# A change to a kernel

A Trainium2 kernel in Tile for eight cores. Each change is traced through the code before it is run; then its result is given, and at the end why.

## The inputs

From the reference program:

~~~python
kernel_name = 'mk_recurrent_d2_jaxref_r8_e3ce61'
~~~

The reference program's inputs, by name, type and shape, before any split over the cores:

~~~text
L0_attn_x: bfloat16 [16, 256, 128]
L0_attn_phazor: bfloat16 [128, 2]
L0_attn_phazor_init: bfloat16 [128, 2]
L0_attn_last_conv_re: bfloat16 [128]
L0_attn_last_conv_im: bfloat16 [128]
L0_ffn_router_w: bfloat16 [128, 32]
L0_ffn_w_gate: bfloat16 [32, 128, 96]
L0_ffn_w_up: bfloat16 [32, 128, 96]
L0_ffn_w_down: bfloat16 [32, 96, 128]
L0_ffn_sh_gate: bfloat16 [128, 256]
L0_ffn_sh_up: bfloat16 [128, 256]
L0_ffn_sh_down: bfloat16 [256, 128]
L0_ffn_sh_gate_w: bfloat16 [128, 1]
L1_attn_wq: bfloat16 [128, 128]
L1_attn_bq: bfloat16 [128]
L1_attn_wk: bfloat16 [128, 128]
L1_attn_bk: bfloat16 [128]
L1_attn_wv: bfloat16 [128, 128]
L1_attn_bv: bfloat16 [128]
L1_ffn_w_gate: bfloat16 [8, 128]
L1_ffn_w_fc: bfloat16 [8, 64, 128]
L1_ffn_w_proj: bfloat16 [8, 128, 64]
~~~

## The kernel

This version passes the check below. Lines that stand in the diff are not repeated here, as marked.

~~~python
import concourse.bass as bass
import concourse.tile as tile
from concourse import mybir
F32 = mybir.dt.float32
F16 = mybir.dt.float16
BF16 = mybir.dt.bfloat16
ALU = mybir.AluOpType
ACT = mybir.ActivationFunctionType
AX = mybir.AxisListType
EPS = 1e-5
def input_shard_spec():
    return {"L0_attn_x": (("core_a", "core_b", "hbm"), None, None)}
def bc(ap, shape):
    return ap.broadcast_to(shape)
def kernel(tc, ins, outs):
    nc = tc.nc
# ... lines 17 to 63 stand in the diff
        Y.dma_start(out=wqkv[:, 2, :], in_=ins["L1_attn_wv"][:, :])
        bq = wp.tile([128, 1], BF16, name="bq")
        Y.dma_start(out=bq[:], in_=ins["L1_attn_bq"][:].unsqueeze(1))
        bv = wp.tile([1, 128], BF16, name="bv")
        Y.dma_start(out=bv[:], in_=ins["L1_attn_bv"][:].unsqueeze(0))
        fcn = wp.tile([128, 4, 128], BF16, name="fcn")
        Y.dma_start(out=fcn[:], in_=ins["L1_ffn_w_fc"].flatten_outer_dims().rearrange("(c p) h -> p c h", p=128))
        pjn = wp.tile([128, 8, 64], BF16, name="pjn")
# ... lines 72 to 337 stand in the diff
        cw1T = sp.tile([8, 512], F16, name="cw1T")
# ... lines 339 to 368 stand in the diff
~~~

## The check

Each version is built for the chip and then run in the instruction-level simulator with its race detector on. The run must end, and the outputs must be finite and agree with the reference within bounds. A version can fail by a data race, a semaphore race, a deadlock, NaN or inf, wrong values, a read of memory that it has not written, or a refusal by the build. The simulator fills memory that was never written with NaN and refuses most reads of bytes that still belong to an earlier tile. Tile gives a tile its slot at its first write; tiles of one tag take their slots in the order in which the code first writes them, while other ready work may be reordered; a deadlock over slots is found when the kernel is built.

## Change 1, to the kernel above

~~~diff
--- before.py
+++ after.py
@@ -17,47 +17,56 @@
     out = outs[0][:, :, :]
     ins = {k: v[tuple(slice(None) for _ in v.shape)] for k, v in ins.items()}
     V, S, G, T, Y = nc.vector, nc.scalar, nc.gpsimd, nc.tensor, nc.sync
+    mul, add, sub = ALU.mult, ALU.add, ALU.subtract
     with (
         tc.sbuf_pool(name="w", bufs=1) as wp,
         tc.sbuf_pool(name="work", bufs=1) as sp,
-        tc.sbuf_pool(name="loop", bufs=6) as lp,
+        tc.sbuf_pool(name="loop", bufs=8) as lp,
         tc.psum_pool(name="pg", bufs=2) as pg,
-        tc.psum_pool(name="pu", bufs=2) as pu,
+        tc.psum_pool(name="pu", bufs=3) as pu,
         tc.psum_pool(name="po", bufs=1) as po,
-        tc.psum_pool(name="pm", bufs=3) as pm,
-        tc.tile_pool(name="dr", bufs=1, space=bass.MemoryType.DRAM) as dp,
+        tc.psum_pool(name="pm", bufs=2) as pm,
     ):
         def ps(shape, dt=F32):
             return pm.tile(shape, dt, tag="m", name="m")
-        S.preload_act_table_set("natural_log_exp_and_others")
+        def gtile(shape=(128, 512), dt=F32):
+            return pg.tile(list(shape), dt, tag="g", name="g")
+        def utile(shape=(128, 512), dt=F32):
+            return pu.tile(list(shape), dt, tag="u", name="u")
         x = sp.tile([128, 4, 128], BF16, name="x")
-        xin = ins["L0_attn_x"].flatten_outer_dims()
-        Y.dma_start(out=x[:], in_=xin.rearrange("(j p) d -> p j d", p=128))
+        for b in range(2):
+            Y.dma_start(out=x[:, 2 * b:2 * b + 2, :].rearrange("p s d -> p (s d)"),
+                        in_=ins["L0_attn_x"][b].rearrange("(p s) d -> p (s d)", s=2))
         rw = wp.tile([128, 33], BF16, name="rw")
+        pz = wp.tile([128, 6], BF16, name="pz")
         S.dma_start(out=rw[:, 0:32], in_=ins["L0_ffn_router_w"][:, :])
         S.dma_start(out=rw[:, 32:33], in_=ins["L0_ffn_sh_gate_w"][:, :])
-        pz = wp.tile([128, 6], BF16, name="pz")
-        Y.dma_start(out=pz[:, 0:2], in_=ins["L0_attn_phazor"][:, :])
-        Y.dma_start(out=pz[:, 2:4], in_=ins["L0_attn_phazor_init"][:, :])
-        Y.dma_start(out=pz[:, 4:5], in_=ins["L0_attn_last_conv_re"][:].unsqueeze(1))
-        Y.dma_start(out=pz[:, 5:6], in_=ins["L0_attn_last_conv_im"][:].unsqueeze(1))
+        S.preload_act_table_set("natural_log_exp_and_others")
+        idf = wp.tile([128, 128], F32, name="idf")
+        G.memset(idf[:], 0.0)
+        G.affine_select(out=idf[:], in_=idf[:], compare_op=ALU.not_equal, fill=1.0, base=0,
+                        pattern=[[-1, 128]], channel_multiplier=1)
+        G.dma_start(out=pz[:, 0:2], in_=ins["L0_attn_phazor"][:, :])
+        G.dma_start(out=pz[:, 2:4], in_=ins["L0_attn_phazor_init"][:, :])
+        G.dma_start(out=pz[:, 4:5], in_=ins["L0_attn_last_conv_re"][:].unsqueeze(1))
+        G.dma_start(out=pz[:, 5:6], in_=ins["L0_attn_last_conv_im"][:].unsqueeze(1))
         wg = wp.tile([128, 32, 96], BF16, name="wg")
         wu = wp.tile([128, 32, 96], BF16, name="wu")
-        wd = wp.tile([128, 24, 128], BF16, name="wd")
-        wdv = ins["L0_ffn_w_down"].flatten_outer_dims().rearrange("(c p) h -> p c h", p=128)
+        wd = wp.tile([128, 4, 768], BF16, name="wd")
+        wdv = ins["L0_ffn_w_down"].flatten_outer_dims()
         wgv = ins["L0_ffn_w_gate"].rearrange("e h i -> h e i")
         wuv = ins["L0_ffn_w_up"].rearrange("e h i -> h e i")
         for q in range(4):
-            Y.dma_start(out=wg[:, 8 * q:8 * q + 8, :], in_=wgv[:, 8 * q:8 * q + 8, :])
-            S.dma_start(out=wu[:, 8 * q:8 * q + 8, :], in_=wuv[:, 8 * q:8 * q + 8, :])
-        Y.dma_start(out=wd[:, 0:12, :], in_=wdv[:, 0:12, :])
-        Y.dma_start(out=wd[:, 12:24, :], in_=wdv[:, 12:24, :])
+            es = slice(8 * q, 8 * q + 8)
+            Y.dma_start(out=wg[:, es, :], in_=wgv[:, es, :])
+            Y.dma_start(out=wu[:, es, :], in_=wuv[:, es, :])
+            Y.dma_start(out=wd[:, q], in_=wdv[768 * q:768 * q + 768, :].rearrange("(p c) h -> p (c h)", c=6))
         shg = wp.tile([128, 256], BF16, name="shg")
         shu = wp.tile([128, 256], BF16, name="shu")
         shd = wp.tile([128, 2, 128], BF16, name="shd")
-        S.dma_start(out=shg[:], in_=ins["L0_ffn_sh_gate"][:, :])
-        S.dma_start(out=shu[:], in_=ins["L0_ffn_sh_up"][:, :])
-        S.dma_start(out=shd[:], in_=ins["L0_ffn_sh_down"].rearrange("(c p) h -> p c h", p=128))
+        Y.dma_start(out=shg[:], in_=ins["L0_ffn_sh_gate"][:, :])
+        Y.dma_start(out=shu[:], in_=ins["L0_ffn_sh_up"][:, :])
+        Y.dma_start(out=shd[:], in_=ins["L0_ffn_sh_down"].rearrange("(c p) h -> p c h", p=128))
         wqkv = wp.tile([128, 3, 128], BF16, name="wqkv")
         Y.dma_start(out=wqkv[:, 0, :], in_=ins["L1_attn_wq"][:, :])
         Y.dma_start(out=wqkv[:, 1, :], in_=ins["L1_attn_wk"][:, :])
@@ -72,266 +81,343 @@
         Y.dma_start(out=pjn[:], in_=ins["L1_ffn_w_proj"].rearrange("e h i -> h e i"))
         rg1 = wp.tile([8, 128], BF16, name="rg1")
         Y.dma_start(out=rg1[:], in_=ins["L1_ffn_w_gate"][:, :])
-        idf = wp.tile([128, 128], F32, name="idf")
-        G.memset(idf[:], 0.0)
-        G.affine_select(out=idf[:], in_=idf[:], compare_op=ALU.not_equal, fill=1.0, base=0,
-                        pattern=[[-1, 128]], channel_multiplier=1)
-        idb = wp.tile([128, 128], BF16, name="idb")
-        G.tensor_copy(out=idb[:], in_=idf[:])
-        idh = wp.tile([128, 128], F16, name="idh")
-        G.tensor_copy(out=idh[:], in_=idf[:])
         onesb = wp.tile([128, 128], BF16, name="onesb")
         V.memset(onesb[:], 1.0)
+        negc = wp.tile([128, 128], BF16, name="negc")
+        V.memset(negc[:], -1.0 / 128.0)
         epst = wp.tile([128, 1], F32, name="epst")
         V.memset(epst[:], EPS)
-        sel = wp.tile([8, 4, 128], F16, name="sel")
-        G.memset(sel[:], 1.0)
-        G.affine_select(out=sel[:], in_=sel[:], compare_op=ALU.is_ge, fill=0.0, base=0,
-                        pattern=[[128, 4], [1, 128]], channel_multiplier=-64)
-        G.affine_select(out=sel[:], in_=sel[:], compare_op=ALU.is_ge, fill=0.0, base=63,
-                        pattern=[[-128, 4], [-1, 128]], channel_multiplier=64)
-        def layernorm_stats(src, nm):
-            st = sp.tile([128, 4, 6], F32, name="st" + nm)
-            mv = sp.tile([128, 4, 2], F32, name="mv" + nm)
-            rs = sp.tile([128, 4], F32, name="rs" + nm)
-            nm_ = sp.tile([128, 4], F32, name="nm" + nm)
-            for j in range(4):
+        half = wp.tile([128, 1], F32, name="half")
+        V.memset(half[:], -0.5)
+        idb = wp.tile([128, 128], BF16, name="idb")
+        V.tensor_copy(out=idb[:], in_=idf[:])
+        idh = wp.tile([128, 128], F16, name="idh")
+        V.tensor_copy(out=idh[:], in_=idf[:])
+        sel = wp.tile([33, 5, 128], F16, name="sel")
+        V.tensor_copy(out=sel[:, 0:4, :].rearrange("k q (e r) -> k (q e) r", r=16),
+                      in_=bc(idh[0:33, 0:32].unsqueeze(2), [33, 32, 16]))
+        V.tensor_copy(out=sel[:, 4, :], in_=bc(idh[0:33, 32:33], [33, 128]))
+        sel1 = wp.tile([8, 4, 128], F16, name="sel1")
+        V.tensor_scalar(out=sel1[:].rearrange("k c (e i) -> k (c e) i", e=2), in0=bc(idh[0:8, 0:8].unsqueeze(2), [8, 8, 64]),
+                        scalar1=0.5, scalar2=None, op0=mul)
+        p_cs = ps([128, 33])
+        T.matmul(p_cs[:], lhsT=negc[:], rhs=rw[:], start=True, stop=True)
+        rwc = wp.tile([128, 33], F32, name="rwc")
+        rwh = wp.tile([128, 2, 33], F16, name="rwh")
+        V.tensor_tensor(out=rwc[:], in0=p_cs[:], in1=rw[:], op=add)
+        V.tensor_scalar(out=rwc[:, 32:33], in0=rwc[:, 32:33], scalar1=-1.0, scalar2=None, op0=mul)
+        V.tensor_copy(out=rwh[:, 0, :], in_=rwc[:])
+        V.tensor_tensor(out=rwh[:, 1, :], in0=rwc[:], in1=rwh[:, 0, :], op=sub)
+        phf = sp.tile([128, 6], F32, name="phf")
+        G.tensor_copy(out=phf[:], in_=pz[:])
+        sc = sp.tile([128, 8], F32, name="sc")
+        G.tensor_tensor(out=sc[:, 0:2], in0=phf[:, 0:2], in1=phf[:, 0:2], op=mul)
+        G.tensor_tensor(out=sc[:, 2:3], in0=sc[:, 0:1], in1=sc[:, 1:2], op=add)
+        G.tensor_tensor(out=sc[:, 3:4], in0=sc[:, 2:3], in1=half[:], op=ALU.pow)
+        G.tensor_tensor(out=sc[:, 4:5], in0=sc[:, 3:4], in1=sc[:, 3:4], op=mul)
+        G.tensor_tensor(out=sc[:, 4:5], in0=sc[:, 4:5], in1=sc[:, 2:3], op=mul)
+        G.tensor_scalar(out=sc[:, 4:5], in0=sc[:, 4:5], scalar1=-0.5, scalar2=1.5, op0=mul, op1=add)
+        G.tensor_tensor(out=sc[:, 5:6], in0=sc[:, 4:5], in1=sc[:, 3:4], op=mul)
+        X = sp.tile([128, 2, 2, 256], F32, name="X")
+        T1 = sp.tile([128, 2, 2, 128], F32, name="T1")
+        T2 = sp.tile([128, 2, 2, 128], F32, name="T2")
+        G.tensor_tensor(out=X[:, :, 0, 0], in0=phf[:, 0:2], in1=bc(sc[:, 5:6], [128, 2]), op=mul)
+        G.tensor_tensor(out=T1[:, :, 0, 0], in0=X[:, :, 0, 0], in1=bc(phf[:, 2:3], [128, 2]), op=mul)
+        G.tensor_tensor(out=T2[:, :, 0, 0], in0=X[:, :, 0, 0], in1=bc(phf[:, 3:4], [128, 2]), op=mul)
+        G.tensor_tensor(out=X[:, 0, 1, 0:1], in0=T1[:, 0, 0, 0:1], in1=T2[:, 1, 0, 0:1], op=add)
+        G.tensor_tensor(out=X[:, 1, 1, 0:1], in0=T1[:, 1, 0, 0:1], in1=T2[:, 0, 0, 0:1], op=sub)
+        G.tensor_tensor(out=sc[:, 6:7], in0=sc[:, 2:3], in1=sc[:, 5:6], op=mul)
+        G.tensor_scalar(out=phf[:, 5:6], in0=phf[:, 5:6], scalar1=-1.0, scalar2=0.0, op0=mul, op1=add)
+        def level_mul(k, eng):
+            n = 1 << k
+            c, s = X[:, 0, 0, n - 1:n], X[:, 1, 0, n - 1:n]
+            src = X[:, :, :, 0:n].rearrange("p a b t -> p (a b) t")
+            d1 = T1[:, :, :, 0:n].rearrange("p a b t -> p (a b) t")
+            d2 = T2[:, :, :, 0:n].rearrange("p a b t -> p (a b) t")
+            if eng is S:
+                S.mul(out=d1, in_=src, mul=c)
+                S.mul(out=d2, in_=src, mul=s)
+            else:
+                G.tensor_tensor(out=d1, in0=src, in1=bc(c.unsqueeze(2), [128, 4, n]), op=mul)
+                G.tensor_tensor(out=d2, in0=src, in1=bc(s.unsqueeze(2), [128, 4, n]), op=mul)
+        def level_add(k):
+            n = 1 << k
+            G.tensor_tensor(out=X[:, 0, :, n:2 * n], in0=T1[:, 0, :, 0:n], in1=T2[:, 1, :, 0:n], op=sub)
+            G.tensor_tensor(out=X[:, 1, :, n:2 * n], in0=T1[:, 1, :, 0:n], in1=T2[:, 0, :, 0:n], op=add)
+        for k in range(5):
+            level_mul(k, G)
+            level_add(k)
+        def ln_stats(src, st, mv, rs, nm_, js, b):
+            for j in js:
                 V.bn_stats(out=st[:, j, :], in_=src[:, j, :])
-            for j in range(4):
+            for j in js:
                 V.bn_aggr(out=mv[:, j, :], in_=st[:, j, :])
-            S.activation(out=rs[:], in_=mv[:, :, 1], func=ACT.Ln, bias=epst[:])
-            S.activation(out=rs[:], in_=rs[:], func=ACT.Exp, scale=-0.5)
-            V.scalar_tensor_tensor(out=nm_[:], in0=mv[:, :, 0], scalar=-1.0, in1=rs[:], op0=ALU.mult, op1=ALU.mult)
-            return mv, rs, nm_
-        mv0, rs0, nm0 = layernorm_stats(x, "0")
-        xn = sp.tile([128, 4, 128], F16, name="xn")
-        for j in range(4):
-            V.tensor_scalar(out=xn[:, j, :], in0=x[:, j, :], scalar1=rs0[:, j:j + 1], scalar2=nm0[:, j:j + 1],
-                            op0=ALU.mult, op1=ALU.add)
+            a, z = js[0], js[-1] + 1
+            S.activation(out=rs[:, a:z], in_=mv[:, a:z, 1], func=ACT.Ln, bias=epst[:])
+            S.activation(out=rs[:, a:z], in_=rs[:, a:z], func=ACT.Exp, scale=-0.5)
+            V.scalar_tensor_tensor(out=nm_[:, a:z], in0=mv[:, a:z, 0], scalar=-1.0, in1=rs[:, a:z], op0=mul, op1=mul)
         p_xt = ps([128, 4, 128], BF16)
         for j in range(4):
             T.transpose(p_xt[:, j, :], x[:, j, :], idb[:])
         xT = sp.tile([128, 512], BF16, name="xT")
         S.copy(out=xT[:], in_=p_xt[:].rearrange("p j t -> p (j t)"))
-        p_xn = ps([128, 4, 128], F16)
+        st0 = sp.tile([128, 4, 6], F32, name="st0")
+        mv0 = sp.tile([128, 4, 2], F32, name="mv0")
+        rs0 = sp.tile([128, 4], F32, name="rs0")
+        nm0 = sp.tile([128, 4], F32, name="nm0")
+        ln_stats(x, st0, mv0, rs0, nm0, [0, 1, 2, 3], 0)
+        dec = sp.tile([128, 1], F32, name="dec")
+        xn = sp.tile([128, 4, 128], F16, name="xn")
+        for j in range(4):
+            V.tensor_scalar(out=xn[:, j, :], in0=x[:, j, :], scalar1=rs0[:, j:j + 1], scalar2=nm0[:, j:j + 1],
+                            op0=mul, op1=add)
+        p_lg = ps([128, 4, 33])
+        for j in range(4):
+            for k in range(2):
+                T.matmul(p_lg[:, j, :], lhsT=xT[:, 128 * j:128 * j + 128], rhs=rwh[:, k, :],
+                         start=(j == 0 and k == 0), stop=(k == 1), skip_group_check=True)
+        p_xn = utile([128, 4, 128], F16)
+        xnT = sp.tile([128, 512], F16, name="xnT")
         for j in range(4):
             T.transpose(p_xn[:, j, :], xn[:, j, :], idh[:])
-        xnT = sp.tile([128, 512], F16, name="xnT")
-        V.tensor_copy(out=xnT[:], in_=p_xn[:].rearrange("p j t -> p (j t)"))
-        p_lg = ps([128, 5, 33])
-        T.matmul(p_lg[:, 4, :], lhsT=onesb[:], rhs=rw[:], start=True, stop=True, skip_group_check=True)
-        for j in range(4):
-            T.matmul(p_lg[:, j, :], lhsT=xT[:, 128 * j:128 * j + 128], rhs=rw[:], start=False, stop=True, skip_group_check=True)
-        csum = sp.tile([128, 33], F32, name="csum")
-        V.tensor_copy(out=csum[:], in_=p_lg[:, 4, :])
-        lg = sp.tile([128, 4, 33], F32, name="lg")
-        V.tensor_tensor(out=lg[:], in0=bc(csum[:].unsqueeze(1), [128, 4, 33]),
-                        in1=bc(mv0[:, :, 0:1], [128, 4, 33]), op=ALU.mult)
-        V.tensor_tensor(out=lg[:], in0=p_lg[:, 0:4, :], in1=lg[:], op=ALU.subtract)
-        V.tensor_tensor(out=lg[:], in0=lg[:], in1=bc(rs0[:].unsqueeze(2), [128, 4, 33]), op=ALU.mult)
-        V.tensor_scalar(out=lg[:, :, 32:33], in0=lg[:, :, 32:33], scalar1=-1.0, scalar2=80.0, op0=ALU.mult, op1=ALU.min)
-        def topk_softmax(lg, E, k, pe, nm):
-            mx = sp.tile([128, 4, 8], F32, name="mx" + nm)
+        S.copy(out=xnT[:], in_=p_xn[:].rearrange("p j t -> p (j t)"))
+        mx0 = sp.tile([128, 4, 8], F32, name="mx0")
+        for j in range(4):
+            V.max(out=mx0[:, j, :], in_=p_lg[:, j, 0:32])
+        ex = sp.tile([128, 4, 33], F32, name="ex")
+        V.tensor_tensor(out=ex[:, :, 0:32], in0=p_lg[:, :, 0:32], in1=bc(mx0[:, :, 0:1], [128, 4, 32]), op=sub)
+        V.tensor_tensor(out=ex[:, :, 0:32], in0=ex[:, :, 0:32], in1=bc(rs0[:].unsqueeze(2), [128, 4, 32]), op=mul)
+        V.tensor_tensor(out=ex[:, :, 32], in0=p_lg[:, :, 32], in1=rs0[:], op=mul)
+        V.tensor_scalar(out=ex[:, :, 32], in0=ex[:, :, 32], scalar1=80.0, scalar2=None, op0=ALU.min)
+        S.activation(out=ex[:], in_=ex[:], func=ACT.Exp)
+        S.activation(out=dec[:], in_=sc[:, 6:7], func=ACT.Exp, scale=-1.0)
+        mk = sp.tile([128, 4, 32], F32, name="mk")
+        V.tensor_tensor(out=mk[:], in0=p_lg[:, :, 0:32], in1=bc(mx0[:, :, 3:4], [128, 4, 32]), op=ALU.is_ge)
+        cw = sp.tile([128, 4, 33], F16, name="cw")
+        z0 = sp.tile([128, 2, 4], F32, name="z0")
+        cwT = sp.tile([33, 512], F16, name="cwT")
+        cwb = sp.tile([128, 5, 512], F16, name="cwb")
+        def routing2():
+            V.tensor_tensor(out=ex[:, :, 0:32], in0=ex[:, :, 0:32], in1=mk[:], op=mul)
+            V.tensor_reduce(out=z0[:, 0, :], in_=ex[:, :, 0:32], axis=AX.X, op=add)
+            V.tensor_scalar(out=z0[:, 1, :], in0=ex[:, :, 32], scalar1=1.0, scalar2=None, op0=add)
+            V.reciprocal(out=z0[:], in_=z0[:])
+            V.tensor_tensor(out=cw[:, :, 0:32], in0=ex[:, :, 0:32], in1=bc(z0[:, 0, :].unsqueeze(2), [128, 4, 32]), op=mul)
+            V.tensor_copy(out=cw[:, :, 32], in_=z0[:, 1, :])
+            p_cw = ps([33, 4, 128], F16)
             for j in range(4):
-                V.max(out=mx[:, j, :], in_=lg[:, j, 0:E])
-            ex = sp.tile([128, 4, E], F32, name="ex" + nm)
-            V.tensor_tensor(out=ex[:], in0=lg[:, :, 0:E], in1=bc(mx[:, :, 0:1], [128, 4, E]), op=ALU.subtract)
-            S.activation(out=ex[:], in_=ex[:], func=ACT.Exp)
-            mk = sp.tile([128, 4, E], F32, name="mk" + nm)
-            V.tensor_tensor(out=mk[:], in0=lg[:, :, 0:E], in1=bc(mx[:, :, k - 1:k], [128, 4, E]), op=ALU.is_ge)
-            V.tensor_tensor(out=ex[:], in0=ex[:], in1=mk[:], op=ALU.mult)
-            z = sp.tile([128, 4], F32, name="z" + nm)
-            V.tensor_reduce(out=z[:], in_=ex[:], axis=AX.X, op=ALU.add)
-            V.reciprocal(out=z[:], in_=z[:])
-            V.tensor_tensor(out=pe[:, :, 0:E], in0=ex[:], in1=bc(z[:].unsqueeze(2), [128, 4, E]), op=ALU.mult)
-        cw = sp.tile([128, 4, 33], F16, name="cw")
-        topk_softmax(lg, 32, 4, cw, "0")
-        sg = sp.tile([128, 4], F32, name="sg")
-        S.activation(out=sg[:], in_=lg[:, :, 32], func=ACT.Exp)
-        V.tensor_scalar(out=sg[:], in0=sg[:], scalar1=1.0, scalar2=None, op0=ALU.add)
-        V.reciprocal(out=sg[:], in_=sg[:])
-        V.tensor_copy(out=cw[:, :, 32], in_=sg[:])
-        p_cw = ps([33, 4, 128], F16)
-        for j in range(4):
-            T.transpose(p_cw[:, j, :], cw[:, j, :], idh[:])
-        cwT = sp.tile([33, 512], F16, name="cwT")
-        V.tensor_copy(out=cwT[:], in_=p_cw[:].rearrange("p j t -> p (j t)"))
-        cwd = dp.tile([33, 512], F16, name="cwd")
-        Y.dma_start(out=cwd[:], in_=cwT[:])
-        cwb = sp.tile([128, 26, 512], F16, name="cwb")
-        for q in range(2):
-            for (r, c, p0, p1) in [(0, 0, 0, 96), (1, 0, 96, 128), (1, 1, 0, 64), (2, 1, 64, 128), (2, 2, 0, 32), (3, 2, 32, 128)]:
-                n = p1 - p0
-                src = cwd[16 * q + r:16 * q + 16:4, :].unsqueeze(0).broadcast_to([n, 4, 512])
-                Y.dma_start(out=cwb[p0:p1, 12 * q + c:12 * q + 12:3, :], in_=src)
-        Y.dma_start(out=cwb[:, 24, :], in_=cwd[32:33, :].broadcast_to([128, 512]))
-        phf = sp.tile([128, 6], F32, name="phf")
-        G.tensor_copy(out=phf[:], in_=pz[:])
-        sc = sp.tile([128, 8], F32, name="sc")
-        V.tensor_tensor(out=sc[:, 0:2], in0=phf[:, 0:2], in1=phf[:, 0:2], op=ALU.mult)
-        V.tensor_tensor(out=sc[:, 2:3], in0=sc[:, 0:1], in1=sc[:, 1:2], op=ALU.add)
-        S.activation(out=sc[:, 3:4], in_=sc[:, 2:3], func=ACT.Ln)
-        S.activation(out=sc[:, 7:8], in_=sc[:, 3:4], func=ACT.Exp, scale=-0.5)
-        V.scalar_tensor_tensor(out=sc[:, 4:5], in0=sc[:, 7:8], scalar=sc[:, 2:3], in1=sc[:, 7:8], op0=ALU.mult, op1=ALU.mult)
-        V.tensor_scalar(out=sc[:, 4:5], in0=sc[:, 4:5], scalar1=-0.5, scalar2=1.5, op0=ALU.mult, op1=ALU.add)
-        V.tensor_tensor(out=sc[:, 5:6], in0=sc[:, 4:5], in1=sc[:, 7:8], op=ALU.mult)
-        V.tensor_tensor(out=sc[:, 4:5], in0=sc[:, 2:3], in1=sc[:, 5:6], op=ALU.mult)
-        S.activation(out=sc[:, 6:7], in_=sc[:, 4:5], func=ACT.Exp, scale=-1.0)
-        E = sp.tile([128, 2, 256], F32, name="E")
-        V.tensor_scalar(out=E[:, :, 0], in0=phf[:, 0:2], scalar1=sc[:, 5:6], scalar2=None, op0=ALU.mult)
-        rot = sp.tile([128, 8, 2], F32, name="rot")
-        tmpE = sp.tile([128, 2, 256], F32, name="tmpE")
-        for k in range(8):
-            n = 1 << k
-            last = E[:, :, n - 1]
-            G.tensor_scalar(out=rot[:, k, 0:1], in0=E[:, 1, n - 1:n], scalar1=-1.0, scalar2=0.0, op0=ALU.mult, op1=ALU.add)
-            G.tensor_copy(out=rot[:, k, 1:2], in_=E[:, 0, n - 1:n])
-            G.tensor_tensor(out=tmpE[:, :, 0:n], in0=bc(E[:, 1:2, 0:n], [128, 2, n]),
-                            in1=bc(rot[:, k, :].unsqueeze(2), [128, 2, n]), op=ALU.mult)
-            G.tensor_tensor(out=E[:, :, n:2 * n], in0=bc(E[:, 0:1, 0:n], [128, 2, n]),
-                            in1=bc(last.unsqueeze(2), [128, 2, n]), op=ALU.mult)
-            G.tensor_tensor(out=E[:, :, n:2 * n], in0=E[:, :, n:2 * n], in1=tmpE[:, :, 0:n], op=ALU.add)
-        npi = sp.tile([128, 1], F32, name="npi")
-        G.tensor_scalar(out=npi[:], in0=phf[:, 2:3], scalar1=-1.0, scalar2=0.0, op0=ALU.mult, op1=ALU.add)
-        C = sp.tile([128, 2, 256], F32, name="C")
-        tmpC = sp.tile([128, 2, 256], F32, name="tmpC")
-        G.tensor_tensor(out=C[:, 0, :], in0=E[:, 0, :], in1=bc(phf[:, 2:3], [128, 256]), op=ALU.mult)
-        G.tensor_tensor(out=C[:, 1, :], in0=E[:, 1, :], in1=bc(npi[:], [128, 256]), op=ALU.mult)
-        G.tensor_tensor(out=tmpC[:, 0, :], in0=E[:, 1, :], in1=bc(phf[:, 3:4], [128, 256]), op=ALU.mult)
-        G.tensor_tensor(out=tmpC[:, 1, :], in0=E[:, 0, :], in1=bc(phf[:, 3:4], [128, 256]), op=ALU.mult)
-        G.tensor_tensor(out=C[:], in0=C[:], in1=tmpC[:], op=ALU.add)
+                T.transpose(p_cw[:, j, :], cw[:, j, :], idh[:])
+            V.tensor_copy(out=cwT[:], in_=p_cw[:].rearrange("p j t -> p (j t)"))
+        def spread(q, eng):
+            p_b = ps([128, 512])
+            T.matmul(p_b[:], lhsT=sel[:, q, :], rhs=cwT[:], start=True, stop=True)
+            (S.copy if eng is S else V.tensor_copy)(out=cwb[:, q, :], in_=p_b[:])
         ax = sp.tile([128, 2, 2, 256], F32, name="ax")
-        xnT3 = xnT[:].rearrange("p (b t) -> p b t", b=2)
-        for c in range(2):
-            G.tensor_tensor(out=ax[:, c, :, :], in0=xnT3, in1=bc(C[:, c:c + 1, :], [128, 2, 256]), op=ALU.mult)
         gs = sp.tile([128, 2, 2, 256], F32, name="gs")
-        for c in range(2):
-            for b in range(2):
-                V.tensor_tensor_scan(out=gs[:, c, b, :], data0=bc(sc[:, 6:7], [128, 256]), data1=ax[:, c, b, :],
-                                     initial=phf[:, 4 + c:5 + c], op0=ALU.mult, op1=ALU.add)
-        for c in range(2):
-            G.tensor_tensor(out=gs[:, c, :, :], in0=gs[:, c, :, :], in1=bc(E[:, c:c + 1, :], [128, 2, 256]), op=ALU.mult)
         sT = sp.tile([128, 512], F32, name="sT")
-        G.tensor_tensor(out=sT[:], in0=gs[:, 0, :, :].rearrange("p b t -> p (b t)"),
-                        in1=gs[:, 1, :, :].rearrange("p b t -> p (b t)"), op=ALU.subtract)
-        wgf = wg[:].rearrange("p e i -> p (e i)")
-        wuf = wu[:].rearrange("p e i -> p (e i)")
+        def conv_ax():
+            xv = xnT[:].rearrange("d (b s p) -> d b p s", b=2, s=2)
+            for c in range(2):
+                G.tensor_tensor(out=ax[:, c].rearrange("d b (p s) -> d b p s", s=2), in0=xv,
+                                in1=bc(X[:, c, 1:2, :].rearrange("d o (p s) -> d o p s", s=2), [128, 2, 128, 2]), op=mul)
+        def conv_scan(c, b):
+            V.tensor_tensor_scan(out=gs[:, c, b, :], data0=bc(dec[:], [128, 256]), data1=ax[:, c, b, :],
+                                 initial=phf[:, 4 + c:5 + c], op0=mul, op1=add)
+        def conv_post():
+            for c in range(2):
+                G.tensor_tensor(out=ax[:, c], in0=gs[:, c], in1=bc(X[:, c, 0:1, :], [128, 2, 256]), op=mul)
+            G.tensor_tensor(out=sT[:].rearrange("d (b s p) -> d b p s", b=2, s=2),
+                            in0=ax[:, 0].rearrange("d b (p s) -> d b p s", s=2),
+                            in1=ax[:, 1].rearrange("d b (p s) -> d b p s", s=2), op=add)
+        wvT = wp.tile([128, 128], BF16, name="wvT")
+        rgT = wp.tile([128, 8], F32, name="rgT")
+        fcT = wp.tile([128, 512], BF16, name="fcT")
+        pjT = wp.tile([128, 4, 128], BF16, name="pjT")
+        A = wp.tile([128, 128], F16, name="A")
+        cb = wp.tile([128, 1], F32, name="cb")
+        def prep_a():
+            p_w = ps([128, 4, 128], BF16)
+            T.transpose(p_w[:, 0, :], wqkv[:, 2, :], idb[:])
+            T.transpose(p_w[:, 1, 0:8], rg1[:], idb[0:8, 0:8])
+            V.tensor_copy(out=wvT[:], in_=p_w[:, 0, :])
+            V.tensor_copy(out=rgT[:], in_=p_w[:, 1, 0:8])
+        def prep_b():
+            p_a = ps([128, 132])
+            T.matmul(p_a[:, 0:128], lhsT=wqkv[:, 0, :], rhs=wqkv[:, 1, :], start=True, stop=True, skip_group_check=True)
+            T.matmul(p_a[:, 128:129], lhsT=wqkv[:, 1, :], rhs=bq[:], start=False, stop=True, skip_group_check=True)
+            V.tensor_copy(out=A[:], in_=p_a[:, 0:128])
+            V.tensor_copy(out=cb[:], in_=p_a[:, 128:129])
+        def prep_f():
+            p_f = ps([128, 4, 128], BF16)
+            for c in range(4):
+                T.transpose(p_f[:, c, :], fcn[:, c, :], idb[:])
+            S.copy(out=fcT[:], in_=p_f[:].rearrange("p c h -> p (c h)"))
+        def prep_p():
+            p_p = ps([128, 4, 128], BF16)
+            for c in range(4):
+                T.transpose(p_p[:, c, :], pjn[:, 2 * c:2 * c + 2, :].rearrange("p e i -> p (e i)"), idb[:])
+            S.copy(out=pjT[:], in_=p_p[:])
+        NCH = 26
+        COPY_U = {1, 4, 7, 10, 13, 16, 19, 22}
+        POOL_B = {6, 7, 14, 15, 17, 18, 20, 21}
         p_o = po.tile([128, 4, 128], F32, name="p_o")
-        acts = []
-        NCH = 26
+        acts, mids = {}, {}
+        def wslice(w, sh, c):
+            if c >= 24:
+                return sh[:, 128 * (c - 24):128 * (c - 23)]
+            f0 = 768 * (c // 6) + c % 6
+            return w[:].rearrange("h e i -> h (e i)")[:, f0:f0 + 763:6]
+        def up(c):
+            p_g, p_u = gtile(), utile()
+            T.matmul(p_g[:], lhsT=wslice(wg, shg, c), rhs=xnT[:], start=True, stop=True)
+            T.matmul(p_u[:], lhsT=wslice(wu, shu, c), rhs=xnT[:], start=True, stop=True)
+            md = lp.tile([128, 512], F16, tag="md", name="md")
+            if c in COPY_U:
+                si = lp.tile([128, 512], F16, tag="sh", name="sh", bufs=3)
+                S.activation(out=si[:], in_=p_g[:], func=ACT.Silu)
+                uu = lp.tile([128, 512], F16, tag="uu", name="uu", bufs=3)
+                S.copy(out=uu[:], in_=p_u[:])
+                V.tensor_tensor(out=md[:], in0=si[:], in1=uu[:], op=mul)
+            else:
+                si = lp.tile([128, 512], F32, tag="si", name="si", bufs=4)
+                S.activation(out=si[:], in_=p_g[:], func=ACT.Silu)
+                V.tensor_tensor(out=md[:], in0=p_u[:], in1=si[:], op=mul)
+            mids[c] = md
+        def weigh(c):
+            at = lp.tile([128, 512], F16, tag="at", name="at")
+            q = c // 6 if c < 24 else 4
+            (G if c in POOL_B else V).tensor_tensor(out=at[:], in0=mids[c][:], in1=cwb[:, q, :], op=mul)
+            acts[c] = at
         def down(c):
-            wsrc = wd[:, c, :] if c < 24 else shd[:, c - 24, :]
+            if c >= 24:
+                wsrc = shd[:, c - 24, :]
+            else:
+                wsrc = wd[:, c // 6, 128 * (c % 6):128 * (c % 6) + 128]
             for j in range(4):
                 T.matmul(p_o[:, j, :], lhsT=acts[c][:, 128 * j:128 * j + 128], rhs=wsrc,
                          start=(c == 0 and j == 0), stop=(c == NCH - 1), skip_group_check=True)
+        LAGB, LAGD = 1, 4
         for c in range(NCH):
-            lg_ = wgf[:, 128 * c:128 * c + 128] if c < 24 else shg[:, 128 * (c - 24):128 * (c - 23)]
-            lu_ = wuf[:, 128 * c:128 * c + 128] if c < 24 else shu[:, 128 * (c - 24):128 * (c - 23)]
-            p_g = pg.tile([128, 512], F32, tag="g", name="g")
-            p_u = pu.tile([128, 512], F32, tag="u", name="u")
-            T.matmul(p_g[:], lhsT=lg_, rhs=xnT[:], start=True, stop=True)
-            T.matmul(p_u[:], lhsT=lu_, rhs=xnT[:], start=True, stop=True)
-            si = lp.tile([128, 512], F32, tag="si", name="si")
-            S.activation(out=si[:], in_=p_g[:], func=ACT.Silu)
-            pr = lp.tile([128, 512], F16, tag="pr", name="pr")
-            V.tensor_tensor(out=pr[:], in0=p_u[:], in1=si[:], op=ALU.mult)
-            at = lp.tile([128, 512], F16, tag="at", name="at")
-            eng = G if c % 2 else V
-            eng.tensor_tensor(out=at[:], in0=pr[:], in1=cwb[:, min(c, 24), :], op=ALU.mult)
-            acts.append(at)
+            if c == 0:
+                level_mul(5, S)
+                level_add(5)
+            up(c)
+            if c == 0:
+                routing2()
+                level_mul(6, S)
+                level_add(6)
+            if c == 1:
+                spread(0, S)
+            if c == 2:
+                level_mul(7, S)
+                level_add(7)
+                conv_ax()
+            if c in (4, 10, 16, 22):
+                spread((c + 2) // 6, S)
+            if c in (7, 8):
+                for b in range(2):
+                    conv_scan(c - 7, b)
+            if c == 8:
+                conv_post()
+            if c == 13:
+                prep_a()
+            if c == 14:
+                prep_b()
+            if c == 15:
+                prep_f()
+            if c == 17:
+                prep_p()
+            if c >= LAGB:
+                weigh(c - LAGB)
+            if c >= LAGD:
+                down(c - LAGD)
+        for c in range(NCH - LAGB, NCH):
+            weigh(c)
+        p_s = ps([128, 4, 128])
+        for j in range(4):
+            T.transpose(p_s[:, j, :], sT[:, 128 * j:128 * j + 128], idf[:])
+        for c in range(NCH - LAGD, NCH):
             down(c)
-        p_w = ps([128, 4, 128], BF16)
-        T.transpose(p_w[:, 0, :], wqkv[:, 2, :], idb[:])
-        T.transpose(p_w[:, 1, 0:8], rg1[:], idb[0:8, 0:8])
-        wvT = wp.tile([128, 128], BF16, name="wvT")
-        rgT = wp.tile([128, 8], F32, name="rgT")
-        V.tensor_copy(out=wvT[:], in_=p_w[:, 0, :])
-        V.tensor_copy(out=rgT[:], in_=p_w[:, 1, 0:8])
-        p_f = ps([128, 4, 128], BF16)
-        for c in range(4):
-            T.transpose(p_f[:, c, :], fcn[:, c, :], idb[:])
-        fcT = wp.tile([128, 4, 128], BF16, name="fcT")
-        V.tensor_copy(out=fcT[:], in_=p_f[:])
-        p_p = ps([128, 4, 128], BF16)
-        for c in range(4):
-            T.transpose(p_p[:, c, :], pjn[:, 2 * c:2 * c + 2, :].rearrange("p e i -> p (e i)"), idb[:])
-        pjT = wp.tile([128, 4, 128], BF16, name="pjT")
-        V.tensor_copy(out=pjT[:], in_=p_p[:])
-        p_a = ps([128, 132])
-        T.matmul(p_a[:, 0:128], lhsT=wqkv[:, 0, :], rhs=wqkv[:, 1, :], start=True, stop=True)
-        T.matmul(p_a[:, 128:129], lhsT=wqkv[:, 1, :], rhs=bq[:], start=True, stop=True)
-        A = wp.tile([128, 128], F16, name="A")
-        V.tensor_copy(out=A[:], in_=p_a[:, 0:128])
-        cb = wp.tile([128, 1], F32, name="cb")
-        V.tensor_copy(out=cb[:], in_=p_a[:, 128:129])
-        p_s = ps([128, 4, 128])
-        for j in range(4):
-            T.transpose(p_s[:, j, :], sT[:, 128 * j:128 * j + 128], idf[:])
         g0 = sp.tile([128, 4, 128], F32, name="g0")
-        S.activation(out=g0[:], in_=p_o[:], func=ACT.Silu)
         x1 = sp.tile([128, 4, 128], F32, name="x1")
-        V.tensor_tensor(out=x1[:], in0=p_s[:], in1=g0[:], op=ALU.mult)
-        V.tensor_tensor(out=x1[:], in0=x1[:], in1=x[:], op=ALU.add)
-        mv1, rs1, nm1 = layernorm_stats(x1, "1")
+        st1 = sp.tile([128, 4, 6], F32, name="st1")
+        mv1 = sp.tile([128, 4, 2], F32, name="mv1")
+        rs1 = sp.tile([128, 4], F32, name="rs1")
+        nm1 = sp.tile([128, 4], F32, name="nm1")
         xn1 = sp.tile([128, 4, 128], F32, name="xn1")
-        for j in range(4):
-            V.tensor_scalar(out=xn1[:, j, :], in0=x1[:, j, :], scalar1=rs1[:, j:j + 1], scalar2=nm1[:, j:j + 1],
-                            op0=ALU.mult, op1=ALU.add)
-        p_t = ps([128, 4, 128])
-        for j in range(4):
-            T.transpose(p_t[:, j, :], xn1[:, j, :], idf[:])
         x1T = sp.tile([128, 512], F16, name="x1T")
         x1Tf = sp.tile([128, 512], F32, name="x1Tf")
-        S.copy(out=x1T[:], in_=p_t[:].rearrange("p j t -> p (j t)"))
-        V.tensor_copy(out=x1Tf[:], in_=p_t[:].rearrange("p j t -> p (j t)"))
-        p_q = ps([128, 512])
-        T.matmul(p_q[:], lhsT=A[:], rhs=x1T[:], start=True, stop=True)
+        HB = [slice(0, 2), slice(2, 4)]
+        for b in range(2):
+            S.activation(out=g0[:, HB[b], :], in_=p_o[:, HB[b], :], func=ACT.Silu)
+        for b in range(2):
+            V.tensor_tensor(out=x1[:, HB[b], :], in0=p_s[:, HB[b], :], in1=g0[:, HB[b], :], op=mul)
+            V.tensor_tensor(out=x1[:, HB[b], :], in0=x1[:, HB[b], :], in1=x[:, HB[b], :], op=add)
+            for j in (2 * b, 2 * b + 1):
+                V.bn_stats(out=st1[:, j, :], in_=x1[:, j, :])
+                V.bn_aggr(out=mv1[:, j, :], in_=st1[:, j, :])
+            S.activation(out=rs1[:, HB[b]], in_=mv1[:, HB[b], 1], func=ACT.Ln, bias=epst[:])
+            S.activation(out=rs1[:, HB[b]], in_=rs1[:, HB[b]], func=ACT.Exp, scale=-0.5)
+        p_t = gtile([128, 4, 128])
+        for b in range(2):
+            V.scalar_tensor_tensor(out=nm1[:, HB[b]], in0=mv1[:, HB[b], 0], scalar=-1.0, in1=rs1[:, HB[b]], op0=mul, op1=mul)
+            for j in (2 * b, 2 * b + 1):
+                V.tensor_scalar(out=xn1[:, j, :], in0=x1[:, j, :], scalar1=rs1[:, j:j + 1], scalar2=nm1[:, j:j + 1],
+                                op0=mul, op1=add)
+                T.transpose(p_t[:, j, :], xn1[:, j, :], idf[:])
+            hs_ = slice(256 * b, 256 * b + 256)
+            V.tensor_copy(out=x1T[:, hs_], in_=p_t[:, HB[b], :].rearrange("p j t -> p (j t)"))
+            S.copy(out=x1Tf[:, hs_], in_=p_t[:, HB[b], :].rearrange("p j t -> p (j t)"))
         tT = sp.tile([128, 512], F16, name="tT")
-        V.tensor_scalar(out=tT[:], in0=p_q[:], scalar1=cb[:], scalar2=None, op0=ALU.add)
-        p_v = ps([128, 4, 128])
+        p_q = utile()
+        for b in range(2):
+            hs_ = slice(256 * b, 256 * b + 256)
+            T.matmul(p_q[:, hs_], lhsT=A[:], rhs=x1T[:, hs_], start=(b == 0), stop=True, skip_group_check=True)
+            V.tensor_scalar(out=tT[:, hs_], in0=p_q[:, hs_], scalar1=cb[:], scalar2=None, op0=add)
+        p_h, hs = [], []
+        for c in range(4):
+            p_h.append([gtile, utile, utile, gtile][c]())
+            T.matmul(p_h[c][:], lhsT=fcT[:, 128 * c:128 * c + 128], rhs=x1T[:], start=True, stop=True)
+            hh = sp.tile([128, 512], F32, name="hs%d" % c)
+            S.activation(out=hh[:], in_=p_h[c][:], func=ACT.Gelu)
+            hs.append(hh)
+        p_l1 = ps([128, 4, 8])
+        for j in range(4):
+            T.matmul(p_l1[:, j, :], lhsT=x1Tf[:, 128 * j:128 * j + 128], rhs=rgT[:], start=(j == 0), stop=True, skip_group_check=True)
+        isc = float(128 ** -0.5)
+        nmx = sp.tile([128, 4], F32, name="nmx")
+        p_sc = []
+        for b in range(2):
+            p_sc.append(ps([128, 2, 256]) if b == 0 else utile([128, 2, 256]))
+            for j in range(2):
+                q0 = 256 * b + 128 * j
+                T.matmul(p_sc[b][:, j, :], lhsT=tT[:, q0:q0 + 128], rhs=x1T[:, 256 * b:256 * b + 256],
+                         start=(j == 0), stop=True, skip_group_check=True)
+            V.tensor_reduce(out=nmx[:, HB[b]], in_=p_sc[b][:], axis=AX.X, op=ALU.max)
+            V.tensor_scalar(out=nmx[:, HB[b]], in0=nmx[:, HB[b]], scalar1=-isc, scalar2=None, op0=mul)
+        mx1 = sp.tile([128, 4, 8], F32, name="mx1")
+        for j in range(4):
+            V.max(out=mx1[:, j, :], in_=p_l1[:, j, :])
+        ms = sp.tile([128, 4], F32, name="ms")
+        V.tensor_tensor(out=ms[:], in0=mx1[:, :, 0], in1=mx1[:, :, 1], op=add)
+        dd = sp.tile([128, 4, 8], F32, name="dd")
+        V.scalar_tensor_tensor(out=dd[:], in0=p_l1[:], scalar=2.0, in1=bc(ms[:].unsqueeze(2), [128, 4, 8]), op0=mul, op1=sub)
+        S.activation(out=dd[:], in_=dd[:], func=ACT.Tanh, scale=0.5)
+        mk1 = sp.tile([128, 4, 8], F32, name="mk1")
+        V.tensor_tensor(out=mk1[:], in0=p_l1[:], in1=bc(mx1[:, :, 1:2], [128, 4, 8]), op=ALU.is_ge)
+        cw1 = sp.tile([128, 4, 8], F16, name="cw1")
+        V.scalar_tensor_tensor(out=cw1[:], in0=dd[:], scalar=1.0, in1=mk1[:], op0=add, op1=mul)
+        P = sp.tile([128, 4, 256], F16, name="P")
+        Z = sp.tile([128, 4], F32, name="Z")
+        for i in range(4):
+            S.activation(out=P[:, i, :], in_=p_sc[i // 2][:, i % 2, :], func=ACT.Exp, bias=nmx[:, i:i + 1], scale=isc,
+                         accum_out=Z[:, i:i + 1])
+        p_v = gtile([128, 4, 128])
         for j in range(4):
             T.matmul(p_v[:, j, :], lhsT=onesb[0:1, :], rhs=bv[:], start=(j == 0), stop=False, skip_group_check=True)
             T.matmul(p_v[:, j, :], lhsT=x1T[:, 128 * j:128 * j + 128], rhs=wvT[:], start=False, stop=True, skip_group_check=True)
         v = sp.tile([128, 4, 128], F16, name="v")
-        S.copy(out=v[:], in_=p_v[:])
-        isc = float(128 ** -0.5)
-        P = sp.tile([128, 4, 256], F16, name="P")
-        Z = sp.tile([128, 4], F32, name="Z")
-        nmx = sp.tile([128, 4], F32, name="nmx")
-        for b in range(2):
-            p_sc = ps([128, 2, 256])
-            for j in range(2):
-                q0 = 256 * b + 128 * j
-                T.matmul(p_sc[:, j, :], lhsT=tT[:, q0:q0 + 128], rhs=x1T[:, 256 * b:256 * b + 256],
-                         start=True, stop=True, skip_group_check=True)
-            V.tensor_reduce(out=nmx[:, 2 * b:2 * b + 2], in_=p_sc[:], axis=AX.X, op=ALU.max)
-            V.tensor_scalar(out=nmx[:, 2 * b:2 * b + 2], in0=nmx[:, 2 * b:2 * b + 2], scalar1=-isc, scalar2=None, op0=ALU.mult)
-            for j in range(2):
-                i = 2 * b + j
-                S.activation(out=P[:, i, :], in_=p_sc[:, j, :], func=ACT.Exp, bias=nmx[:, i:i + 1], scale=isc,
-                             accum_out=Z[:, i:i + 1])
-        rZ = sp.tile([128, 4], F32, name="rZ")
-        V.reciprocal(out=rZ[:], in_=Z[:])
-        p_pt = ps([128, 4, 2, 128], F16)
-        for i in range(4):
-            for k in range(2):
-                T.transpose(p_pt[:, i, k, :], P[:, i, 128 * k:128 * k + 128], idh[:])
-        PT = sp.tile([128, 4, 2, 128], F16, name="PT")
-        V.tensor_copy(out=PT[:], in_=p_pt[:])
-        p_av = ps([128, 4, 128])
-        for i in range(4):
-            for k in range(2):
-                T.matmul(p_av[:, i, :], lhsT=PT[:, i, k, :], rhs=v[:, 2 * (i // 2) + k, :],
-                         start=(i == 0 and k == 0), stop=(k == 1), skip_group_check=True)
-        s1 = sp.tile([128, 4, 128], F32, name="s1")
-        V.tensor_tensor(out=s1[:], in0=p_av[:], in1=bc(rZ[:].unsqueeze(2), [128, 4, 128]), op=ALU.mult)
-        p_l1 = ps([128, 4, 8])
-        for j in range(4):
-            T.matmul(p_l1[:, j, :], lhsT=x1Tf[:, 128 * j:128 * j + 128], rhs=rgT[:], start=(j == 0), stop=True, skip_group_check=True)
-        lg1 = sp.tile([128, 4, 8], F32, name="lg1")
-        V.tensor_copy(out=lg1[:], in_=p_l1[:])
-        cw1 = sp.tile([128, 4, 8], F16, name="cw1")
-        topk_softmax(lg1, 8, 2, cw1, "1")
+        V.tensor_copy(out=v[:], in_=p_v[:])
         p_c1 = ps([8, 4, 128], F16)
         for j in range(4):
             T.transpose(p_c1[:, j, :], cw1[:, j, :], idh[:])
@@ -339,30 +425,46 @@
         V.tensor_copy(out=cw1T[:], in_=p_c1[:].rearrange("p j t -> p (j t)"))
         p_o1 = po.tile([128, 4, 128], F32, name="p_o")
         for c in range(4):
-            p_h = pg.tile([128, 512], F32, tag="g", name="g")
-            T.matmul(p_h[:], lhsT=fcT[:, c, :], rhs=x1T[:], start=True, stop=True)
-            hs = lp.tile([128, 512], F32, tag="si", name="si")
-            S.activation(out=hs[:], in_=p_h[:], func=ACT.Gelu)
-            p_e = pu.tile([128, 512], F32, tag="u", name="u")
-            T.matmul(p_e[:], lhsT=sel[:, c, :], rhs=cw1T[:], start=True, stop=True)
+            p_e = [utile, utile, gtile, gtile][c]()
+            T.matmul(p_e[:], lhsT=sel1[:, c, :], rhs=cw1T[:], start=True, stop=True)
             ha = lp.tile([128, 512], F16, tag="at", name="at")
-            V.tensor_tensor(out=ha[:], in0=p_e[:], in1=hs[:], op=ALU.mult)
+            V.tensor_tensor(out=ha[:], in0=p_e[:], in1=hs[c][:], op=mul)
             for j in range(4):
                 T.matmul(p_o1[:, j, :], lhsT=ha[:, 128 * j:128 * j + 128], rhs=pjT[:, c, :],
                          start=(c == 0 and j == 0), stop=(c == 3), skip_group_check=True)
+        rZ = sp.tile([128, 4], F32, name="rZ")
+        p_av = gtile([128, 4, 128])
+        PT = sp.tile([128, 4, 2, 128], F16, name="PT")
+        for b in range(2):
+            V.reciprocal(out=rZ[:, HB[b]], in_=Z[:, HB[b]])
+            V.tensor_scalar(out=rZ[:, HB[b]], in0=rZ[:, HB[b]], scalar1=0.5, scalar2=None, op0=mul)
+            p_pt = utile([128, 2, 2, 128], F16)
+            for j in range(2):
+                for k in range(2):
+                    T.transpose(p_pt[:, j, k, :], P[:, 2 * b + j, 128 * k:128 * k + 128], idh[:])
+            V.tensor_copy(out=PT[:, HB[b]], in_=p_pt[:])
+            for j in range(2):
+                for k in range(2):
+                    T.matmul(p_av[:, 2 * b + j, :], lhsT=PT[:, 2 * b + j, k, :], rhs=v[:, 2 * b + k, :],
+                             start=(b == 0 and j == 0 and k == 0), stop=(k == 1), skip_group_check=True)
         th = sp.tile([128, 4, 128], F32, name="th")
         S.activation(out=th[:], in_=p_o1[:], func=ACT.Tanh, scale=0.5)
         hg = sp.tile([128, 4, 128], F32, name="hg")
-        V.scalar_tensor_tensor(out=hg[:], in0=th[:], scalar=1.0, in1=p_o1[:], op0=ALU.add, op1=ALU.mult)
-        V.tensor_tensor(out=hg[:], in0=hg[:], in1=s1[:], op=ALU.mult)
-        mine = sp.tile([128, 512], BF16, name="mine")
-        V.scalar_tensor_tensor(out=mine[:].rearrange("p (j d) -> p j d", j=4), in0=hg[:], scalar=0.5, in1=x1[:],
-                               op0=ALU.mult, op1=ALU.add)
-        every = sp.tile([128, 8, 512], BF16, name="every")
-        with tc.collective(replica_groups=[list(range(8))], shared_outs=[every[:]], sems=1) as cc:
-            (recv,) = cc.sems
-            cc.remote_dma_broadcast_einops(every[:], mine[:], remote_sem=recv, repeat="R p f -> S p R f")
-            cc.wait_inc(recv, 16, acquire=[every[:]])
-        ov = out.flatten_outer_dims().rearrange("(r j p) d -> p r j d", p=128, j=4)
-        for r in range(8):
-            (Y if r % 2 else S).dma_start(out=ov[:, r, :, :], in_=every[:, r, :].rearrange("p (j d) -> p j d", j=4))
+        V.scalar_tensor_tensor(out=hg[:], in0=th[:], scalar=1.0, in1=p_o1[:], op0=add, op1=mul)
+        mine = [sp.tile([128, 256], BF16, name="mine%d" % b) for b in range(2)]
+        every = [sp.tile([128, 8, 256], BF16, name="every%d" % b) for b in range(2)]
+        for b in range(2):
+            V.tensor_tensor(out=hg[:, HB[b], :], in0=p_av[:, HB[b], :], in1=hg[:, HB[b], :], op=mul)
+            for s in range(2):
+                j = 2 * b + s
+                V.scalar_tensor_tensor(out=mine[b][:, 128 * s:128 * s + 128], in0=hg[:, j, :], scalar=rZ[:, j:j + 1],
+                                       in1=x1[:, j, :], op0=mul, op1=add)
+        ov = out.flatten_outer_dims().rearrange("(r b p s) d -> b p r (s d)", p=128, b=2, s=2)
+        with tc.collective(replica_groups=[list(range(8))], shared_outs=[every[0][:], every[1][:]], sems=2) as cc:
+            for b in range(2):
+                cc.remote_dma_broadcast_einops(every[b][:], mine[b][:], remote_sem=cc.sems[b], repeat="R p f -> S p R f")
+            for b in range(2):
+                cc.wait_inc(cc.sems[b], 16, acquire=[every[b][:]])
+        for b in range(2):
+            for h in range(2):
+                (Y, S)[h].dma_start(out=ov[b][:, 4 * h:4 * h + 4, :], in_=every[b][:, 4 * h:4 * h + 4, :])
~~~

### Trace

1. The diff, in order.
   - Pools: `lp` bufs 6 to 8, `pu` 2 to 3, `pm` 3 to 2, DRAM pool removed; helpers `gtile` and `utile` added.
   - Loads: `x` as token 2p+s, `pz` from the GpSimd queue, `wd` as [128,4,768], others moved to `Y`.
   - Constants: `negc`, `half`, `sel` [33,5,128], `sel1` [8,4,128], centred router weights `rwc`/`rwh`.
   - Phazor chain: `X`, `T1`, `T2` on G and S replace `E`, `rot`, `C`.
   - Router: statistics and softmax read `p_lg` in PSUM; `spread` replaces the DRAM bounce through `cwd`.
   - Expert loop: strided weights, lags 1 and 4, tags `md`, `sh`, `uu`, `si`, `at`; interleaved scan and preparation.
   - Second layer: half batches, a tanh router, new PSUM tags.
   - Output: two `mine`/`every` pairs, two semaphores, permuted store.

2. PSUM space: pg 2 + pu 3 + po 1 + pm 2 = 8 banks. The Trainium skill's PSUM page gives 8 banks of 2 KiB per partition. The widest tile is 512 fp32, one bank. The total fits exactly. In SBUF, `cwb` falls from 26 KiB to 5 KiB per partition, while the loop tags go from 24 KiB to md 8 + sh 3 + uu 3 + si 8 + at 8 = 30 KiB, and `hs0..3` add 8 KiB. On these figures the net is a fall of 7 KiB.

3. Does the new token order agree everywhere? `x[p, 2b+s]` holds token 2p+s of batch b. Transposed columns run (b, s, p), and `conv_ax` reads `xnT` as "d (b s p) -> d b p s" and writes time as (p s). `conv_post` writes `sT` back as (b s p), so `p_s[:, j]` lines up with `x[:, j]`. Attention takes all 256 keys of its batch without a mask, as the removed code did, so key order does not matter. The store "(r b p s) d" restores 2p+s.

4. Chunk mapping. `f0 = 768*(c//6) + c%6`, slice `f0:f0+763:6`, gives 128 columns. For c=0: 0..762; c=13: q=2, f0=1537; c=23: 2309..3071, inside 3072. `wd[p, q, c%6]` holds row 768q+6p+c%6, the same row. Its expert is 8q + (6p+r)//96 = 8q + p//16, since r<6. `sel` repeats each identity column 16 times, giving the same expert. Chunks 24 and 25 use q=4, column 32. The mapping matches.

5. Is `cwb` written before each read? `spread(0)` at c=1 precedes `weigh(0)` in that trip. Spreads 1, 2, 3 and 4 come at c=4, 10, 16, 22; the first readers are weigh(6) at 7, weigh(12) at 13, weigh(18) at 19 and weigh(24) at 25. `cwT` comes from `routing2` at c=0. Each write stands first.

6. Router arithmetic. `negc` gives minus the column mean, so `rwc` is centred and x·rwc = (x−mean)·w. The hi/lo pair sums in PSUM. Only j=0,k=0 starts; does j=1,k=0 add to old data? The Trainium skill's PSUM page says a starting matmul clears the bits of its whole bank, so j=1,k=0 overwrites and k=1 adds. Max and the threshold precede the positive factor rs0, so selection is unchanged. Column 32 is negated, capped at 80, exponentiated, then 1/(1+e). Finite and equal to the old gate.

7. Phazor recurrence. `X[:,:,0,0]` is u; `X[:,0,1,0]` = E0·p2+E1·p3 and `X[:,1,1,0]` = E1·p2−E0·p3, the latter minus the removed `C[1]`. That conjugate rotates by u like E. With n=1, 32, 128, index n−1 holds u^n and entries n..2n−1 are produced from 0..n−1; at k=7 it ends at 256. The sign change is matched by negating `phf[:,5:6]` and by `op=add` in `conv_post`. `sc[:,6]` = |u|²·rsqrt = |u|, so `dec` agrees. T1 and T2 are 128 wide, enough for n=128.

8. Operand legality. G operands here (`xnT`, `X`, `ax`, `gs`, `mids`, `cwb`) are all SBUF, which satisfies the rule that GpSimd cannot touch PSUM. VectorE instructions have at most one PSUM input: `p_u` with `si`, `p_s` with `g0`, `p_o1` with `th`, `p_av` with `hg`. `S.mul` with a [128,1] scale and `ALU.pow` on G are new operands; a per-partition scale is an ACTIVATE form, while the Trainium skill does not say which ALU functions GpSimd takes. `half` is written by `V.memset` before the pow. The convolution views have four dims with the partition.

9. Loop slots. `md` has 8 slots with lag 1; `at` has 8 with lag 4, and `down(c-4)` reads c−4 when c−1 is written: four live. `sh`, `uu` and `si` die inside the trip. `pg` has 2 slots, each freed by a Silu. `p_lg` in `m` is last read by `mk`, before `p_cw` and the first spread. Is there a cycle? Every reader stands before the next request of its slot, so none forms.

10. Scan: c=7 and 8 call `conv_scan(0,b)` and `conv_scan(1,b)`; `conv_ax` stands at c=2, `conv_post` at c=8 after both. `conv_post` overwrites `ax` after the scans read it; Tile orders that WAR. The transposes of `sT` come after the loop.

11. Second-layer slots. g order: p_t, p_h0, p_h3, p_v, p_e2, p_e3, p_av. p_v waits on Gelu of p_h0, p_e2 on that of p_h3, p_av on the product from p_e2; all precede. u order: p_q, p_h1, p_h2, p_sc1, p_e0, p_e1, two p_pt. p_sc1 needs `tT`, already made from p_q; p_e0 needs p_h1's Gelu. m order: p_s, p_l1, p_sc0, p_c1: p_c1 takes p_l1's slot after `mk1`. No request waits on a later reader.

12. PSUM flags there. `p_q` half 1 uses start=False: half 0 cleared the bank and wrote columns 0..255 only, so 256..511 overwrite. Its input `x1T` half 1 is also made later. In `p_av`, each later (b,j) region starts with clear bits and k=1 adds. `prep_b` column 128 overwrites likewise. Engine sharing of a bank is serialized by Tile.

13. Top-2 softmax: dd = 2l−(m1+m2); tanh(dd/2)+1 is twice sigmoid of the gap; `sel1` carries 0.5. `sel1` column m of chunk c selects expert 2c+m//64, matching `pjT`. Non-selected entries are masked to zero. The final 0.5 sits in `rZ`, with `(th+1)*p_o1*p_av*rZ + x1`, equal to the removed expression.

14. Collective: each half has its own buffer and semaphore, and `wait_inc(cc.sems[b], 16, acquire=[every[b][:]])` precedes the stores. Separate semaphores keep one half's arrivals from meeting the other's wait. Stores cover r 0..3 and 4..7 for each b. Removing `cwd` takes its DMAs and their waits together with their data.

15. No fault found. The riskiest new access is the strided chunk with its spread weight; it closes at `f0 = 768 * (c // 6) + c % 6` against the `wd` load with `c=6`. The remaining doubt is `ALU.pow` on G at build. The forecast is a pass.

Verdict before the run: it passes the check (chance of passing: 84 in 100).

### Result

The version passed the check.

## Why change 1 passed

A near version was refused by the build:

~~~text
AssertionError: matmul: the stationary operand (lhsT) lowers to [[3072, 128], [96, 8], [2, 16]], which must be a [K, M] pattern with exactly one free dimension (got 3 dims including the partition dim); slice or rearrange lhsT so its free dims merge (the compiler back end: "RHS AP can only have one free dimension")
~~~

From that version to this one:

~~~diff
--- before.py
+++ after.py
@@ -53,5 +53,6 @@
         wg = wp.tile([128, 32, 96], BF16, name="wg")
         wu = wp.tile([128, 32, 96], BF16, name="wu")
-        wd = wp.tile([128, 4, 3, 256], BF16, name="wd")
+        wd = wp.tile([128, 4, 768], BF16, name="wd")
+        wdv = ins["L0_ffn_w_down"].flatten_outer_dims()
         wgv = ins["L0_ffn_w_gate"].rearrange("e h i -> h e i")
         wuv = ins["L0_ffn_w_up"].rearrange("e h i -> h e i")
@@ -60,7 +61,5 @@
             Y.dma_start(out=wg[:, es, :], in_=wgv[:, es, :])
             Y.dma_start(out=wu[:, es, :], in_=wuv[:, es, :])
-            for c in range(3):
-                Y.dma_start(out=wd[:, q, c, :].rearrange("(e r) f -> e r f", e=8),
-                            in_=ins["L0_ffn_w_down"][es, 32 * c:32 * c + 32, :].rearrange("e (r s) h -> e r (s h)", s=2))
+            Y.dma_start(out=wd[:, q], in_=wdv[768 * q:768 * q + 768, :].rearrange("(p c) h -> p (c h)", c=6))
         shg = wp.tile([128, 256], BF16, name="shg")
         shu = wp.tile([128, 256], BF16, name="shu")
@@ -267,7 +266,6 @@
             if c >= 24:
                 return sh[:, 128 * (c - 24):128 * (c - 23)]
-            q, c2, s = c // 6, (c % 6) // 2, c % 2
-            return w[:, 8 * q:8 * q + 8, 32 * c2 + s:32 * c2 + s + 32 - s:2] if False else \
-                w[:, 8 * q:8 * q + 8, 32 * c2:32 * c2 + 32].rearrange("h e (r s) -> h s e r", s=2)[:, s]
+            f0 = 768 * (c // 6) + c % 6
+            return w[:].rearrange("h e i -> h (e i)")[:, f0:f0 + 763:6]
         def up(c):
             p_g, p_u = gtile(), utile()
@@ -295,6 +293,5 @@
                 wsrc = shd[:, c - 24, :]
             else:
-                q, c2, s = c // 6, (c % 6) // 2, c % 2
-                wsrc = wd[:, q, c2, 128 * s:128 * s + 128]
+                wsrc = wd[:, c // 6, 128 * (c % 6):128 * (c % 6) + 128]
             for j in range(4):
                 T.matmul(p_o[:, j, :], lhsT=acts[c][:, 128 * j:128 * j + 128], rhs=wsrc,
~~~

The rule comes from the message: a matmul's stationary operand must be a [K, M] pattern with exactly one free dimension. The change feeds `wg` and `wu` to `lhsT` with a stride, and a strided view there is what the build refused in the near version.

The near version took its columns from `w[:, 8 * q:8 * q + 8, 32 * c2:32 * c2 + 32].rearrange("h e (r s) -> h s e r", s=2)[:, s]`. That gives 8 experts at step 96 and 16 columns at step 2, which is the message's `[[3072, 128], [96, 8], [2, 16]]`. Sixteen steps of 2 span 32, not 96, so the two free dims cannot merge.

This version flattens first and takes `[:, f0:f0 + 763:6]`. The step is 6, and 96/6 = 16 columns per expert, so the step carries across every expert boundary. The result is one free dim of 128 at step 6. The kernel before the change met the rule with `wgf[:, 128 * c:128 * c + 128]`, also one dim.

The rows still have to pair. The `wd` load with `c=6` puts row 768q+6p+r at partition p, block r, and `wsrc` takes block `c % 6`. Column p of chunk c is 768q+6p+c%6, the same row. Its expert is 8q+p//16, which `sel` repeats 16 times. The simulator pass shows the values agree; no run on a chip was made.

The trace in hindsight. The forecast was right. One line of step 7 is false as written: `X[:,:,0,0]`, which it calls u, is the phazor already scaled to unit modulus, so `sc[:,2]` and `sc[:,6]` are the squared modulus and the modulus of the unscaled phazor, not |u|² and |u|; its conclusion that `dec` agrees still holds. Step 4 decided it: the slices 0..762 and 2309..3071 recount to 128 columns each, and the expert p//16 agrees with `sel`. It checked which rows are taken, though, and never asked how many free dims the stationary operand has; step 8 went over operand legality without `lhsT`. Step 15 named the strided chunk as the riskiest access but closed it only against the `wd` load. The open doubt in steps 8 and 15, `ALU.pow` on G, is settled for build and simulator by the pass, as is `S.mul` with a [128,1] scale.

To carry over. When a change makes a matmul's `lhsT` a strided or regrouped view, work out its lowered steps and counts and check that the free dims merge into one, then check that the rows of the weights that later meet its output, here `wd`, follow the same order.
